# A change to a kernel

A Trainium2 kernel in raw Bass. Each change is traced through the code before it is run; then its result is given, and at the end why.

## The inputs

From the reference program:

~~~python
kernel_name = 'mk_vit_tower_d1_tok_img1024_r4_0c5a11'
~~~

The reference program's inputs, by name, type and shape:

~~~text
x: float32 [16, 3, 96, 96]
L0_tok_weight: float32 [256, 768]
L0_tok_class_token: float32 [1, 1, 256]
L0_tok_pos_embedding: float32 [1, 1, 256]
L0_attn_Wqkv: float32 [256, 768]
L0_attn_Wout: float32 [256, 256]
L0_attn_bout: float32 [256]
L0_ffn_w_q: float32 [256, 512]
L0_ffn_w_k: float32 [256, 512]
L0_ffn_w_gate: float32 [256, 64]
L0_ffn_value_experts: float32 [8, 8, 256, 64]
L0_ffn_output_experts: float32 [8, 8, 64, 256]
~~~

## The kernel

This version passes the check below. Parts that the changes do not touch are left out, as marked.

~~~python
from contextlib import ExitStack
import numpy as np
import concourse.bass as bass
from concourse import mybir
from concourse.alu_op_type import AluOpType as ALU
ACT = mybir.ActivationFunctionType
AX = mybir.AxisListType.X
F32 = mybir.dt.float32
F32R = mybir.dt.float32r
BF16 = mybir.dt.bfloat16
U8 = mybir.dt.uint8
P = 128
B, CH, IMG, PATCH = 16, 3, 96, 16
SIDE = IMG // PATCH
NPATCH = SIDE * SIDE
S = NPATCH + 1
D = 256
KC = D // P
DIN = PATCH * PATCH * CH
DC = DIN // P
T = B * S
GI = 3
G = -(-B // GI)
R = GI * S
RL = -(-R // 16) * 16
TP = G * R
NT = -(-T // P)
HALF = T // 2
NH1, DH1 = 16, 16
PAIRS = NH1 // 2
JP = 4
RT = 2
JS = JP // RT
BI = 4
NB = B // BI
UN = KC * BI
NH2, DH2, NE = 8, 64, 8
C2 = NH2 // 2
OEU = 4
NOU = C2 * NE // OEU
MEU = 2
NMU = C2 * NE // MEU
NMR = 4
TI = [range(t * P // S, (min((t + 1) * P, T) - 1) // S + 1) for t in range(NT)]
TI_MAX = max(len(i) for i in TI)
TROWS = [min(P, T - t * P) for t in range(NT)]
ROUND = 12582912.0
Q_EPS = 1e-5
BIG = 3.0e38
_C = {}
# ... lines 51 to 55 left out
NCONST = _w
def shape_constants():
    c = np.zeros((P, NCONST), np.float32)
    def put(name, a):
        c[:a.shape[0], _C[name][0]:_C[name][0] + a.shape[1]] = a
# ... lines 61 to 76 left out
    put("rank", np.tile(np.arange(NE, 0, -1, dtype=np.float32), (P, 1)))
# ... lines 78 to 84 left out
def bcast(ap, axis, n):
    v = ap.unsqueeze(axis)
    shape = list(v.shape)
    shape[axis] = n
    return v.to_broadcast(shape)
def vit_block(nc, x, tokw, vecs, consts, wqkv, wout, w2, ve, oe, mask_rows, out):
    with ExitStack() as ctx:
        def sem(name):
            return ctx.enter_context(nc.semaphore(name))
        def sbuf(stack, name, shape, dt=F32, side="left"):
            return stack.enter_context(nc.sbuf_tensor(name, shape, dt, side=side))
        cst = sbuf(ctx, "cst", [P, NCONST])
# ... lines 97 to 105 left out
        NVR = 2
# ... lines 107 to 109 left out
        stat6 = sbuf(ctx, "stat6", [R, 2, 6])
        mv = sbuf(ctx, "mv", [R, 2, G, 2])
        lnv = sbuf(ctx, "lnv", [R, 2, G])
        rstd = sbuf(ctx, "rstd", [R, 2, G])
        xhat = sbuf(ctx, "xhat", [R, 2, D])
# ... lines 115 to 127 left out
        NQB = 3
        qb = sbuf(tok, "qb", [R, NQB, DIN], BF16)
        NQT = 4
# ... lines 131 to 189 left out
        NOR, NOE = 4, 2
        def oe_units(name, n, dt):
            return [sbuf(last, f"{name}{u}", [P, OEU, D], dt) for u in n]
# ... lines 193 to 198 left out
        RAW = [0] + [(u - 1) % 2 for u in range(1, NOU)]
        w2s.close()
        NGR = 3
# ... lines 202 to 204 left out
        ps = ctx.enter_context(nc.psum_tensor("ps", [P, 8, 512], F32))
# ... lines 206 to 220 left out
        sm = {n: sem(n) for n in names}
        def cols(name, rows=P):
            a, b = _C[name]
            return cst[0:rows, a:b]
        def images(g):
            return min(GI, B - g * GI)
        def split3(pe, o, lhi, llo, rhi, rlo, start, stop):
            pe.matmul(o, llo, rhi, start=start, stop=False)
            pe.matmul(o, lhi, rlo, start=False, stop=False)
            return pe.matmul(o, lhi, rhi, start=False, stop=stop)
        NV = B // 2
        def qk_set(hf, c):
            return [("qk", hf, c, kind) for kind in range(4)]
        PJ = qk_set(0, 0) + qk_set(0, 1) + [("v", m, 0, 0) for m in range(NV // 2)] + qk_set(1, 0)
        PJ += [("v", m, 0, 0) for m in range(NV // 2, NV)] + qk_set(1, 1)
        NPJ, NEARLY = len(PJ), KC * 4
        PJB = [6, 7, 0, 1] + [2, 3, 4, 5] + [6, 7, 0, 1] + [2, 3, 4, 5] + [6, 7, 0, 1] + [6, 7, 4, 5]
        PJPREV = [max([m for m in range(n) if PJB[m] == PJB[n]], default=-1) for n in range(NPJ)]
        QSTEPS = 5
        def act_reads(n):
            return len([j for j in PJ[:n + 1] if j[0] == "v" or j[3] % 2 == 0])
        def rope_reads(n):
            return QSTEPS * len([j for j in PJ[:n - PJ[n][3] % 2] if j[0] == "qk" and j[3] % 2 == 0]) + 2
        QK2 = [(hf, c, kind) for hf in range(2) for c in range(C2) for kind in "kq"]
        PV_AT = 1
        PVB = [4 + 2 * ((c - 1) % 2) for c in range(C2)]
        NOP = (NB - 1) * BI * S // R
        OPB = [(4 + g // 2, g % 2 * D) if g < NOP else (1, (g - NOP) * D) for g in range(G)]
        D_ORDER = [("turn", 0), ("turn", 1), ("turn", 2), ("gate", 0), ("qk", 0), ("out", 4), ("out", 5),
# ... lines 250 to 253 left out
        GATES = [range(t, min(t + 2, NT)) for t in range(0, NT, 2)]
        LAST = (NE - 1) * NT
        JOBS = [(e, t, 0, NH2) for e in range(NE - 1) for t in range(NT)]
        JOBS += [(NE - 1, t, k, k + NH2 // 2) for k in (0, NH2 // 2) for t in range(NT)]
        NJ = len(JOBS)
        JBANK = [4 + n % 4 for n in range(NJ)]
        JPREV = [max([m for m in range(n) if JBANK[m] == JBANK[n]], default=-1) for n in range(NJ)]
        OE_EARLY = [NT * (NVR + 1) + 3, NT * (NVR + 2) + 3, LAST - 1]
        SOFT = [NT - 1 + NT * g for g in range(G)]
        LAG_MAX, LAG_SUM, LAG_TURN = 1, 4, 8
        TILE_G = [TI[t][-1] // GI for t in range(NT)]
        def soft_at(n, lag):
            return [g for g in range(G) if SOFT[g] + lag == n]
        def turn_at(n):
            return [t for t in range(NT) if SOFT[TILE_G[t]] + LAG_TURN == n]
        def groups_of(t):
            return -(-min((t + 1) * P, T) // R)
        START = [("turn", 0), ("turn", 1), ("total", 0), ("bias", 0), ("turn", 2), ("embed", 0), ("turn", 3), ("embed", 1),
                 ("turn", 4), ("embed", 2), ("turn", 5), ("x", 0), ("embed", 3), ("x", 1), ("embed", 4), ("x", 2),
                 ("embed", 5), ("x", 3), ("job", 0), ("x", 4), ("job", 1), ("x", 5), ("job", 2), ("job", 3)]
        NSTART = len([w for w in START if w[0] == "job"])
        block = ctx.enter_context(nc.Block())
        @block.sync
        def _(sp):
            def x_load(g):
                sp.dma_start(xp[:, g, :], x[g]).then_inc(x_in[g], 16)
            x_load(0)
            sp.dma_start(cst[:, 0:P], consts[:, 0:P]).then_inc(ident_in, 16)
            x_load(1)
            sp.dma_start(tw[:], tokw).then_inc(tokw_in, 16)
            x_load(2)
            x_load(3)
            sp.dma_start(cst[:, P:], consts[:, P:]).then_inc(const_in, 16)
            sp.dma_start(vrow[:], vecs).then_inc(vec_in, 16)
            x_load(4)
# ... lines 289 to 294 left out
            def ve_load(e):
                sp.wait_ge(sm["vehi_ready"], e - NVR + 1)
                sp.wait_ge(sm["velo_ready"], e - NVR + 1)
                sp.dma_start(veraw[:, e % NVR], ve[e]).then_inc(ve_in[e % NVR], 16)
            def oe_load(u):
                before = [v for v in range(u) if RAW[v] == RAW[u]]
                if before:
                    sp.wait_ge(sm["oehi_ready"], before[-1] + 1)
                    sp.wait_ge(sm["oelo_ready"], before[-1] + 1)
                sp.dma_start(oeraw[RAW[u]][:], oe[u]).then_inc(oe_in[u % NOR], 16)
            def mask_load(w):
                if w >= NMR:
                    sp.wait_ge(sm["glo_ready"], MEU * (w - NMR + 1))
                c, e = w * MEU // NE, w * MEU % NE
                for p_ in range(2):
                    r0 = (2 * c + p_) * NE + e
                    sp.dma_start(maskb[p_ * DH2:(p_ + 1) * DH2, w % NMR],
                                 bcast(mask_rows[r0:r0 + MEU], 0, DH2)).then_inc(mask_in[w % NMR], 16)
# ... lines 313 to 339 left out
        def _(pool):
# ... lines 341 to 343 left out
            def qkv_lo(b):
                pool.wait_ge(sm["wqhi_ready"], b + 1)
                pool.tensor_tensor(wqlo[:, b], wqraw[:, b], wqhi[:, b].bitcast(F32),
                                   ALU.subtract).then_inc(sm["wqlo_ready"], 1)
            for g in range(G):
                pool.wait_ge(sm["sq_done"], g + 1)
                s_ = slice(g, g + 1)
                pool.tensor_scalar(msq[:, s_], ssq[:, s_], 1.0 / DIN, 1e-6, ALU.mult, ALU.add).then_inc(sm["msq_ready"], 1)
                pool.wait_ge(sm["msq_ready"], g + 1)
                pool.tensor_tensor(rrms[:, s_], msq[:, s_], half_neg[0:R, 0:1], ALU.pow).then_inc(sm["rrms_ready"], 1)
            pool.wait_ge(const_in, 16)
            pool.tensor_copy(gate_sel[:], bcast(cols("hsel", NH2 * NE), 2, DH2)).then_inc(sm["pool_setup"], 1)
            def w2_lo(n):
                pool.wait_ge(sm["w2hi_ready"], n + 1)
                part = slice(n % 2 * W2C // 2, (n % 2 + 1) * W2C // 2)
                pool.tensor_tensor(w2lo[:, n // 2, part], w2raw[:, n // 2, part], w2hi[:, n // 2, part].bitcast(F32),
                                   ALU.subtract).then_inc(sm["w2lo_ready"], 1)
            def rstd_of(which, g):
                pool.wait_ge(sm["lnv_ready"], which * G + g + 1)
                pool.tensor_tensor(rstd[:, which, g:g + 1], lnv[:, which, g:g + 1], half_neg[0:R, 0:1],
                                   ALU.pow).then_inc(sm["rstd_ready"], 1)
            rstd_of(0, 0)
            rstd_of(0, 1)
            for g in range(G - 1):
                pool.wait_ge(sm["xhat_ready"], g + 1 if g + 2 < G else G)
                qkv_lo(g)
                if g + 2 < G:
                    rstd_of(0, g + 2)
            pool.wait_ge(sm["x1lo_ready"], G)
            for g in range(G):
                pool.tensor_tensor(h[:, g], h[:, g], biasb[:, 1], ALU.add).then_inc(sm["h0b_ready"], 1)
            for n in range(4):
                pool.wait_ge(sm["den_ps"], max(n - 1, 0) + 1)
                w2_lo(n)
            def ve_lo(e):
                if e >= NVR:
                    pool.wait_ge(sm["ve_ps"], NT * (e - NVR + 1))
                pool.wait_ge(sm["vehi_ready"], e + 1)
                pool.tensor_tensor(velo[:, e % NVR], veraw[:, e % NVR], vehi[:, e % NVR].bitcast(F32),
                                   ALU.subtract).then_inc(sm["velo_ready"], 1)
# ... lines 384 to 391 left out
            def less_max(g):
                k, n = g % 2, C2 * images(g)
                pool.wait_ge(sm["sc_ready"], g + 1)
                pool.tensor_tensor(sc[:, k, 0:n], sc[:, k, 0:n], bcast(mx2[:, k, 0:n], 2, S),
                                   ALU.subtract).then_inc(sm["sub_ready"], 1)
            def probabilities(g):
                k, ni = g % 2, images(g)
                n = C2 * ni
                pool.wait_ge(sm["rs_ready"], g + 1)
                pool.tensor_tensor(prob[:, :, g * R:g * R + ni * S].rearrange("p c (i s) -> p c i s", s=S),
                                   pe2[:, k, 0:n].rearrange("p (c i) s -> p c i s", c=C2),
                                   bcast(rs2[:, k, 0:n].rearrange("p (c i) -> p c i", c=C2), 3, S),
                                   ALU.mult).then_inc(sm["p2_ready"], 1)
            def oe_lo(u):
                pool.wait_ge(sm["oehi_ready"], u + 1)
                pool.tensor_tensor(oelo[u % NOR][:], oeraw[RAW[u]][:], oehi[u % NOR][:].bitcast(F32),
                                   ALU.subtract).then_inc(sm["oelo_ready"], 1)
# ... lines 409 to 424 left out
        def _(act):
            def square(g):
                act.wait_ge(x_in[g], 16)
                if g >= 2:
                    act.wait_ge(sm["sq_done"], g - 1)
                act.activation(sqjunk[:, g % 2], xp[0:R, g], ACT.Square,
                               accum_out=ssq[:, g:g + 1]).then_inc(sm["sq_done"], 1)
            def round_up(g):
                act.wait_ge(sm["qpar"], g + 1)
                act.activation(xp[0:R, g], xp[0:R, g], ACT.Copy, bias=ROUND,
                               scale=qsc[:, g:g + 1]).then_inc(sm["yround_ready"], 1)
            def quantised_T(g):
                act.wait_ge(sm["qT_ps"], g + 1)
                if g >= NQT:
                    act.wait_ge(sm["proj_ps"], g - NQT + 1)
                src = ps[:, g % 2, :].bitcast(BF16)[:, 0:DC * (R + 1)].rearrange("p (c t) -> p c t", c=DC)
                act.activation(qT[:, g % NQT, :, 0:R], src[:, :, 0:R], ACT.Copy).then_inc(sm["qT2_sb"], 1)
            def x1_hi(g):
                act.wait_ge(sm["x1T_ps"], g + 1)
                act.activation(x1hi[:, :, g * R:(g + 1) * R],
                               ps[:, 4 + g % 2, 0:KC * R].rearrange("p (c t) -> p c t", c=KC),
                               ACT.Copy).then_inc(sm["x1hi_ready"], 1)
            def wq_hi(b):
                act.wait_ge(wqkv_in, 16)
                act.activation(wqhi[:, b], wqraw[:, b], ACT.Copy).then_inc(sm["wqhi_ready"], 1)
            def w2_hi(n):
                part = slice(n % 2 * W2C // 2, (n % 2 + 1) * W2C // 2)
                act.wait_ge(w2_in, 16)
                act.activation(w2hi[:, n // 2, part], w2raw[:, n // 2, part], ACT.Copy).then_inc(sm["w2hi_ready"], 1)
            def proj_read(n):
                what, a, c, kind = PJ[n]
# ... lines 456 to 476 left out
            def bias_rows():
                act.wait_ge(sm["bias_ps"], 1)
                act.activation(biasb[:], ps[0:R, 7, :].rearrange("p (a d) -> p a d", a=2),
                               ACT.Copy).then_inc(sm["bias_sb"], 1)
            square(0)
            round_up(0)
# ... lines 483 to 489 left out
            act.wait_ge(sm["tern_pre"], 1)
            act.activation(tern[:], tw[:], ACT.Copy, bias=-ROUND).then_inc(sm["tern_ready"], 1)
            round_up(2)
            square(5)
# ... lines 494 to 511 left out
            def x1_pairs(hf):
                tc, im = slice(hf * HALF, (hf + 1) * HALF), slice(hf * B // 2, (hf + 1) * B // 2)
                for once, twice in ((x1hi, x1hi2), (x1lo, x1lo2)):
                    src = once[:, :, tc].bitcast(F32).rearrange("p c (i s) -> p c i s", s=S)
                    for p_ in range(2):
                        act.activation(twice[:, :, im, p_], src, ACT.Copy).then_inc(sm["x1_twice"], 1)
            def exps(b, kind):
                if kind == 0 and b >= 2:
                    act.wait_ge(sm["pv_ps"], b - 1)
                if kind == 1 and b >= 1:
                    act.wait_ge(sm["den_ps"], b)
                for t in range(2):
                    act.wait_ge(sm["s_ps"], 4 * b + 2 * kind + t + 1)
                    src = ps[0:2 * S, 2 * t:2 * t + 2, 0:KC * 2 * JS * S]
                    if kind == 0:
                        dst = en[:, b % 2, t].rearrange("p r c i j s -> p r (c i j s)")
                    else:
                        src = src.rearrange("p r (c x) -> p r c x", c=KC)
                        dst = ed[:, :, :, 2 * t:2 * t + 2].rearrange("p r c i j s -> p r c (i j s)")
                    act.activation(dst, src, ACT.Exp, scale=DH1 ** -0.5).then_inc(sm["exp_ready"], 1)
            for n in range(NPJ):
                proj_read(n)
                if n == 2:
                    x1_pairs(0)
                elif n == 6:
                    x1_pairs(1)
            def ve_hi(e):
                act.wait_ge(ve_in[e % NVR], 16 * (e // NVR + 1))
                if e >= NVR:
                    act.wait_ge(sm["ve_ps"], NT * (e - NVR + 1))
                act.activation(vehi[:, e % NVR], veraw[:, e % NVR], ACT.Copy).then_inc(sm["vehi_ready"], 1)
            for b in range(NB):
                exps(b, 0)
                exps(b, 1)
                if b < NVR:
                    ve_hi(b)
            def x2_hi(g):
                act.wait_ge(sm["x2T_ps"], g + 1)
                src = ps[:, 2 + g % 2, 0:2 * KC * R].rearrange("p (a c t) -> p a c t", a=2, c=KC)
                act.activation(h1T[:, :, g * R:(g + 1) * R], src[:, 1], ACT.Copy)
                act.activation(x2hi[:, :, g * R:(g + 1) * R], src[:, 0], ACT.Copy).then_inc(sm["x2hi_ready"], 1)
            def exp_gate(t):
                act.wait_ge(sm["gate_ps"], t + 1)
                act.activation(ez[0:TROWS[t], t], ps[0:TROWS[t], t % 2, 0:NH2 * NE], ACT.Exp,
                               scale=-1.0).then_inc(sm["ez_ready"], 1)
            def qk2_evac(n):
                hf, c, kind = QK2[n]
                act.wait_ge(sm["qk2_ps"], n + 1)
                src, col = ps[:, 4 + n % 4, 0:HALF], slice(hf * HALF, (hf + 1) * HALF)
                if kind == "k":
                    act.activation(k2[:, c, col], src, ACT.Copy).then_inc(sm["qk2_ready"], 1)
                else:
                    for p_ in range(2):
                        ins = act.activation(q2[:, c, 8 * hf:8 * hf + 8, p_], src.rearrange("p (i s) -> p i s", s=S),
                                             ACT.Copy, scale=cols("par")[:, 2 + p_:3 + p_])
                    ins.then_inc(sm["qk2_ready"], 1)
            for kind, n in D_ORDER:
                if kind == "turn":
                    x2_hi(n)
                elif kind == "gate":
                    exp_gate(n)
                elif kind == "qk":
                    qk2_evac(n)
            def first_expert(g):
                act.wait_ge(sm["ve_ps"], g + 1)
                act.activation(v2[0:TROWS[g], g].rearrange("p a b -> p (a b)"), ps[0:TROWS[g], 4 + g % 4, :],
                               ACT.Copy).then_inc(sm["sel0_ready"], 1)
            def exp2(g):
                act.wait_ge(sm["sub_ready"], g + 1)
                if g >= 2:
                    act.wait_ge(sm["p2_ready"], g - 1)
                n = C2 * images(g)
                act.activation(pe2[:, g % 2, 0:n], sc[:, g % 2, 0:n], ACT.Exp).then_inc(sm["e2_ready"], 1)
            def gmT_evac(g):
                act.wait_ge(sm["gmT_ps"], g + 1)
                act.activation(gmThi[:, g * P:g * P + TROWS[g]], ps[0:NH2 * NE, g % 2, 0:TROWS[g]],
                               ACT.Copy).then_inc(sm["gmThi_ready"], 1)
            def spread_p(t):
                m = TROWS[t]
                act.wait_ge(sm["pt_ps"], t + 1)
                src = ps[0:m, t % 2, 0:NH2 * S].rearrange("p (h s) -> p h s", h=NH2)
                for j in range(len(TI[t])):
                    ins = act.activation(ptb[0:m, t, :, j], src, ACT.Copy,
                                         scale=cols("blk", m)[:, t * TI_MAX + j:t * TI_MAX + j + 1])
                ins.then_inc(sm["ptb_ready"], 1)
            def oe_hi(u):
                act.wait_ge(oe_in[u % NOR], 16 * (u // NOR + 1))
                if u >= NOR:
                    act.wait_ge(sm["main_ps"], OEU * (u - NOR + 1))
                act.activation(oehi[u % NOR][:], oeraw[RAW[u]][:], ACT.Copy).then_inc(sm["oehi_ready"], 1)
            for g in range(NT):
                first_expert(g)
                gmT_evac(g)
            ve_hi(NVR)
            for n in range(2 * C2):
                c, hf = n // 2, n % 2
                act.wait_ge(sm["gateb_ps"], n + 1)
                act.activation(gateb[:, c, hf * HALF:(hf + 1) * HALF], ps[:, hf, 0:HALF],
                               ACT.Copy).then_inc(sm["gateb_ready"], 1)
            for n in range(NT, NJ):
                if n % NT == 0 and n // NT + NVR - 1 in range(NVR + 1, NE):
# ... lines 613 to 619 left out
            def oT_hi(c):
                act.wait_ge(sm["ot_ready"], c)
                if c >= 2:
                    act.wait_ge(sm["glo_ready"], (c - 1) * NE)
                act.activation(oT[:, c % 2, 0], ot[:], ACT.Copy).then_inc(sm["oThi_ready"], 1)
            for u in range(len(OE_EARLY), NOU):
                oe_hi(u)
# ... lines 627 to 629 left out
        def _(dve):
            count = {}
            def step(name, ins):
                count[name] = count.get(name, 0) + 1
                ins.then_inc(sm[name], 1)
                dve.wait_ge(sm[name], count[name])
            def absmax(g):
                dve.wait_ge(x_in[g], 16)
                dve.tensor_reduce(amax[:, g:g + 1], xp[0:R, g], AX, ALU.max,
                                  apply_absolute_value=True).then_inc(sm["amaxed"], 1)
            def quant_scales(groups):
                def each(op):
                    for g in groups:
                        op(slice(g, g + 1)).then_inc(sm["qchain"], 1)
                    count["qchain"] = count.get("qchain", 0) + len(groups)
                    dve.wait_ge(sm["qchain"], count["qchain"])
                dve.wait_ge(sm["rrms_ready"], groups[-1] + 1)
                dve.wait_ge(sm["amaxed"], groups[-1] + 1)
                each(lambda s_: dve.tensor_scalar(amc[:, s_], amax[:, s_], rrms[:, s_], Q_EPS, ALU.mult, ALU.max))
                each(lambda s_: dve.reciprocal(iam[:, s_], amc[:, s_]))
                for g in groups:
                    s_ = slice(g, g + 1)
                    dve.scalar_tensor_tensor(out=qsc[:, s_], in0=rrms[:, s_], scalar=127.0, in1=iam[:, s_],
                                             op0=ALU.mult, op1=ALU.mult).then_inc(sm["qpar"], 1)
            def quantised(g):
                dve.wait_ge(sm["yround_ready"], g + 1)
                if g >= NQB:
                    dve.wait_ge(sm["qT_ps"], g - NQB + 1)
                dve.tensor_scalar(qb[:, g % NQB], xp[0:R, g], ROUND, 127.0, ALU.subtract,
                                  ALU.min).then_inc(sm["qb_ready"], 1)
            def ln_stats(which, g):
                step("lnchain", dve.bn_stats(stat6[:, which], h[:, g]))
                step("lnchain", dve.bn_aggr(mv[:, which, g], stat6[:, which]))
                dve.tensor_scalar(lnv[:, which, g:g + 1], mv[:, which, g, 1:2], 1e-5, None,
                                  ALU.add).then_inc(sm["lnv_ready"], 1)
            def ln_apply(which, g):
                n = which * G + g
                dve.wait_ge(sm["rstd_ready"], n + 1)
                if g >= 2:
                    dve.wait_ge(sm["x2T_ps" if which else "x1T_ps"], g - 1)
                dve.tensor_scalar(xhat[:, g % 2], h[:, g], mv[:, which, g, 0:1], rstd[:, which, g:g + 1],
                                  ALU.subtract, ALU.mult).then_inc(sm["xhat_ready"], 1)
            def embed(g):
                dve.wait_ge(sm["proj_ps"], g + 1)
                if g == 0:
                    dve.wait_ge(sm["bias_sb"], 1)
                    dve.wait_ge(sm["dqs_ready"], 1)
                step("h0_ready", dve.scalar_tensor_tensor(
                    out=h[:, g], in0=ps[0:R, 2 + g % 2, 0:D], scalar=dqs[:, g:g + 1], in1=biasb[:, 0],
                    op0=ALU.mult, op1=ALU.add))
                ln_stats(0, g)
            def x1_lo(g):
                dve.wait_ge(sm["x1hi_ready"], g + 1)
                tc = slice(g * R, (g + 1) * R)
                dve.tensor_tensor(x1lo[:, :, tc], ps[:, 4 + g % 2, 0:KC * R].rearrange("p (c t) -> p c t", c=KC),
                                  x1hi[:, :, tc].bitcast(F32), ALU.subtract).then_inc(sm["x1lo_ready"], 1)
            absmax(0)
            dve.wait_ge(ident_in, 16)
            dve.tensor_copy(ident_bf[:], cols("ident")).then_inc(sm["ident_ready"], 1)
# ... lines 689 to 692 left out
            dve.wait_ge(tokw_in, 16)
            dve.tensor_reduce(small[:, 0:1], tw[:], AX, ALU.add, apply_absolute_value=True).then_inc(sm["wabs"], 1)
            quantised(1)
            dve.wait_ge(sm["tot_ps"], 1)
            step("wscale", dve.tensor_scalar(small[:, 1:2], ps[:, 6, 0:1], 1.0 / (D * DIN), Q_EPS, ALU.mult, ALU.max))
            step("wscale", dve.reciprocal(small[:, 2:3], small[:, 1:2]))
            step("clip_t", dve.tensor_scalar(tw[:], tw[:], small[:, 2:3], 1.0, ALU.mult, ALU.min))
            dve.tensor_scalar(tw[:], tw[:], -1.0, ROUND, ALU.max, ALU.add).then_inc(sm["tern_pre"], 1)
            absmax(2)
            quant_scales([2])
            absmax(3)
            quant_scales([3])
            quantised(2)
            step("wscale", dve.tensor_scalar(small[:, 3:4], small[:, 1:2], 1.0 / 127.0, None, ALU.mult))
            absmax(4)
            absmax(5)
# ... lines 709 to 731 left out
            def rope(hf, c, kinds=(0, 2)):
                im = slice(hf * B // 2, (hf + 1) * B // 2)
                def by_image(a):
                    return a.rearrange("p (i s) -> p i s", s=S)
                def many(ins):
                    ins.then_inc(sm["rope_t"], 1)
                    count["rope_t"] = count.get("rope_t", 0) + 1
                cos, sin = bcast(cols("cos"), 1, B // 2), bcast(cols("sin"), 1, B // 2)
                for kind in kinds:
# ... lines 741 to 745 left out
                    dve.wait_ge(sm["act_read"], act_reads(n))
                    step("rope_t", dve.tensor_tensor(tmp, own, cos, ALU.mult))
                    step("rope_t", dve.tensor_tensor(tmp, tmp, part, ALU.add))
                    dst, par = (krot, 0) if kind else (qrot, 4)
                    for j in range(2):
                        many(dve.tensor_scalar(dst[:, c, im, j], tmp, cols("par")[:, par + j:par + j + 1], None, ALU.mult))
            def causal(b):
                for t in range(2):
                    dve.wait_ge(sm["exp_ready"], 4 * b + t + 1)
                    v = en[:, b % 2, t].rearrange("p r c i j s -> p (r c i j) s")
                    dve.tensor_tensor(v, v, bcast(cols("keep", 2 * S), 1, 2 * KC * JP),
                                      ALU.mult).then_inc(sm["en_ready"], 1)
# ... lines 758 to 765 left out
            def denominators(b):
                if b:
                    dve.wait_ge(sm["yT_ready"], b)
                dve.wait_ge(sm["den_ps"], b + 1)
                dve.reciprocal(rden[:], ps[:, 5 + 2 * (b % 2), 0:UN * S]).then_inc(sm["rden_ready"], 1)
            def normalise(b):
                dve.wait_ge(sm["rden_ready"], b + 1)
                dve.wait_ge(sm["pv_ps"], b + 1)
                dve.tensor_tensor(yT[:, :, b * BI * S:(b + 1) * BI * S],
                                  ps[:, 4 + 2 * (b % 2), 0:UN * S].rearrange("p (c t) -> p c t", c=KC),
                                  rden[:].rearrange("p (c t) -> p c t", c=KC), ALU.mult).then_inc(sm["yT_ready"], 1)
            for b in range(1, NB - 1):
                causal(b)
                denominators(b - 1)
                normalise(b - 1)
            denominators(NB - 2)
            normalise(NB - 2)
            causal(NB - 1)
            def residual(g):
                dve.wait_ge(sm["op_ps"], g // 2 * 2 + 2)
                dve.wait_ge(sm["h0b_ready"], g + 1)
                step("h1_ready", dve.tensor_tensor(
                    h[:, g], h[:, g], ps[0:R, OPB[g][0], OPB[g][1]:OPB[g][1] + D], ALU.add))
                ln_stats(1, g)
            def x2_lo(g):
                dve.wait_ge(sm["x2hi_ready"], g + 1)
                tc = slice(g * R, (g + 1) * R)
                dve.tensor_tensor(x2lo[:, :, tc], ps[:, 2 + g % 2, 0:KC * R].rearrange("p (c t) -> p c t", c=KC),
                                  x2hi[:, :, tc].bitcast(F32), ALU.subtract).then_inc(sm["x2lo_ready"], 1)
            residual(0)
            residual(1)
            ln_apply(1, 0)
            residual(2)
            ln_apply(1, 1)
            x2_lo(0)
            ln_apply(1, 2)
            x2_lo(1)
            x2_lo(2)
            denominators(NB - 1)
            normalise(NB - 1)
            residual(3)
# ... lines 807 to 814 left out
            def gates(tiles):
                m, n, w = TROWS[tiles[0]], len(tiles), slice(tiles[0], tiles[-1] + 1)
                dve.wait_ge(sm["ez_ready"], tiles[-1] + 1)
                def heads(a):
                    return a.rearrange("p t h e -> p (t h) e")
                z, gt, eq, hot = ez[0:m, w], heads(gate[0:m, w]), heads(geq[0:m, 0:n]), heads(onehot[0:m, w])
                top, first = gtop[0:m, w].rearrange("p t h -> p (t h)"), grk[0:m, 0:n].rearrange("p t h -> p (t h)")
                step("gchain", dve.tensor_scalar(z, z, 1.0, None, ALU.add))
                step("gchain", dve.reciprocal(gt.rearrange("p a b -> p (a b)"), z.rearrange("p t x -> p (t x)")))
                step("gchain", dve.tensor_reduce(top, gt, AX, ALU.max))
                step("gchain", dve.tensor_tensor(eq, gt, bcast(top, 2, NE), ALU.is_equal))
                step("gchain", dve.tensor_tensor(eq, eq, bcast(cols("rank", m), 1, n * NH2), ALU.mult))
                step("gchain", dve.tensor_reduce(first, eq, AX, ALU.max))
                step("gchain", dve.tensor_tensor(hot, eq, bcast(first, 2, NE), ALU.is_equal))
                dve.tensor_tensor(heads(gm[0:m, w]), hot, gt, ALU.mult).then_inc(sm["gm_ready"], 1)
            def row_max(g):
                k, n = g % 2, C2 * images(g)
                dve.wait_ge(sm["s2_ps"], g + 1)
                if g >= 2:
                    dve.wait_ge(sm["e2_ready"], g - 1)
                src = ps[0:2 * S, 2 + g % 2, 0:n * S].rearrange("p (u s) -> p u s", s=S)
                step("schain", dve.tensor_tensor(sc[:, k, 0:n], src, bcast(cols("cbias", 2 * S), 1, n), ALU.add))
                dve.tensor_reduce(mx2[:, k, 0:n], sc[:, k, 0:n], AX, ALU.max).then_inc(sm["sc_ready"], 1)
            def row_sum(g):
                k, n = g % 2, C2 * images(g)
                dve.wait_ge(sm["e2_ready"], g + 1)
                if g >= 2:
                    dve.wait_ge(sm["p2_ready"], g - 1)
                step("schain", dve.tensor_reduce(sm2[:, k, 0:n], pe2[:, k, 0:n], AX, ALU.add))
                dve.reciprocal(rs2[:, k, 0:n], sm2[:, k, 0:n]).then_inc(sm["rs_ready"], 1)
            def gate_halves(t):
                dve.wait_ge(sm["gmThi_ready"], t + 1)
                tc, m = slice(t * P, t * P + TROWS[t]), TROWS[t]
                dve.tensor_tensor(gmTlo[:, tc], ps[0:NH2 * NE, t % 2, 0:m], gmThi[:, tc].bitcast(F32),
                                  ALU.subtract).then_inc(sm["gmTlo_ready"], 1)
                dve.tensor_scalar(maskT[:, tc], gmThi[:, tc].bitcast(F32), 0.0, None,
                                  ALU.is_gt).then_inc(sm["maskT_ready"], 1)
            def select(n):
                e, t, h0, h1 = JOBS[n]
                dve.wait_ge(sm["ve_ps"], n + 1)
                if e == 1:
                    dve.wait_ge(sm["sel0_ready"], t + 1)
                else:
                    dve.wait_ge(sm["sel_ready"], n - 2 * NT + 1)
                m = TROWS[t]
                dve.copy_predicated(v2[0:m, t, h0:h1], bcast(onehot[0:m, t, h0:h1, e], 2, DH2),
                                    ps[0:m, JBANK[n], 0:(h1 - h0) * DH2].rearrange("p (a b) -> p a b", b=DH2)).then_inc(
                    sm["sel_ready"], 1)
# ... lines 863 to 887 left out
            def oe_lo(u):
                dve.wait_ge(sm["oehi_ready"], u + 1)
                if u >= NOR:
                    dve.wait_ge(sm["main_ps"], OEU * (u - NOR + 1))
                dve.tensor_tensor(oelo[u % NOR][:], oeraw[RAW[u]][:], oehi[u % NOR][:].bitcast(F32),
                                  ALU.subtract).then_inc(sm["oelo_ready"], 1)
            def by_half(a):
                return a.rearrange("p (a t) -> p a t", a=2)
# ... lines 896 to 917 left out
            for m in range(KC):
                for hf in range(2):
                    dve.wait_ge(sm["acc_done"], 2 * m + hf + 1)
                    dve.tensor_tensor(yo[:, m, hf], ps[:, 2 * m + hf, 0:HALF], h1T[:, m, hf * HALF:(hf + 1) * HALF],
                                      ALU.add).then_inc(sm["out_ready"], 1)
        @block.tensor
        def _(pe):
            def bias_job():
                pe.wait_ge(const_in, 16)
                pe.wait_ge(vec_in, 16)
                for a in range(2):
                    ins = pe.matmul(ps[0:R, 7, a * D:(a + 1) * D], cols("rowsel", 3)[:, a * R:(a + 1) * R], vrow[:],
                                    start=True, stop=True)
                ins.then_inc(sm["bias_ps"], 1)
            def total_job():
                pe.wait_ge(sm["pool_setup"], 2)
                pe.wait_ge(sm["wabs"], 1)
                pe.matmul(ps[:, 6, 0:1], ones[:], small[:, 0:1], start=True, stop=True).then_inc(sm["tot_ps"], 1)
            def qT_there(g):
                pe.wait_ge(sm["qT2_sb"], g + 1)
            def turn_q(g):
                pe.wait_ge(sm["qb_ready"], g + 1)
                if g == 0:
                    pe.wait_ge(sm["ident_ready"], 1)
                if g >= 2:
                    qT_there(g - 2)
                dst = ps[:, g % 2, :].bitcast(BF16)
                for c in range(DC):
                    ins = pe.transpose(dst[:, c * (R + 1):c * (R + 1) + R], qb[:, g % NQB, c * P:(c + 1) * P],
                                       ident_bf[0:R, 0:R])
                ins.then_inc(sm["qT_ps"], 1)
            def embed(g):
                qT_there(g)
                if g == 0:
                    pe.wait_ge(sm["tern_ready"], 1)
                if g >= 2:
                    pe.wait_ge(sm["h0_ready"], g - 1)
                for c in range(DC):
                    ins = pe.matmul(ps[0:R, 2 + g % 2, 0:D], qT[:, g % NQT, c, 0:R], tern[:, c * D:(c + 1) * D],
                                    start=(c == 0), stop=(c == DC - 1))
                ins.then_inc(sm["proj_ps"], 1)
            def turn_x(g):
                pe.wait_ge(sm["xhat_ready"], g + 1)
                if g >= 2:
                    pe.wait_ge(sm["x1lo_ready"], g - 1)
                for c in range(KC):
                    ins = pe.transpose(ps[:, 4 + g % 2, c * R:(c + 1) * R], xhat[:, g % 2, c * P:(c + 1) * P],
                                       cst[0:R, 0:R])
                ins.then_inc(sm["x1T_ps"], 1)
            WB = (0, 2, 1, 3)
            def bank_free(m):
                if PJ[m][0] == "v" or PJ[m][3] % 2 == 0:
                    pe.wait_ge(sm["act_read"], act_reads(m))
                if PJ[m][0] == "qk":
                    pe.wait_ge(sm["rope_t"], rope_reads(m))
# ... lines 973 to 1014 left out
            def scores(b, kind):
# ... lines 1016 to 1022 left out
                for t in range(2):
                    if b + kind:
                        pe.wait_ge(sm["exp_ready"], 4 * b + 2 * kind + t - 1)
                    for ii in range(2):
                        i = b * BI + 2 * t + ii
                        for c in range(KC):
                            o = (c * 2 + ii) * JS * S
                            for r in range(RT):
                                rows = slice(r * P // RT, (r + 1) * P // RT)
                                key = (kun if kind else krot)[rows, c, i].rearrange("p a b -> p (a b)")
                                qry = (qun if kind else qrot)[rows, c, i].rearrange("p a b -> p (a b)")
                                ins = pe.matmul(ps[0:2 * S, 2 * t + r, o:o + JS * S], key, qry, start=True, stop=True)
                    ins.then_inc(sm["s_ps"], 1)
            def attend(b):
# ... lines 1037 to 1041 left out
                for ii in range(BI):
# ... lines 1043 to 1046 left out
                    for c in range(KC):
                        u = c * BI + ii
                        for j in range(JP):
                            vv = vblk[:, b * BI + ii, c * JP + j].rearrange("p a b -> p (a b)")
                            ins = pe.matmul(ps[32 * j:32 * j + 32, 4 + 2 * (b % 2), u * S:(u + 1) * S], vv,
                                            en[:, b % 2, ii // 2, j // JS, c, ii % 2, j % JS], start=True, stop=True)
                ins.then_inc(sm["pv_ps"], 1)
            def denominators(b):
                pe.wait_ge(sm["exp_ready"], 4 * b + 4)
                if b < 2:
                    pe.wait_ge(sm["act_read"], act_reads(NPJ - 1))
                    pe.wait_ge(sm["rope_t"], rope_reads(NPJ - 1))
                if b >= 2:
                    pe.wait_ge(sm["yT_ready"], b - 1)
                for j in range(JP):
                    ins = pe.matmul(ps[32 * j:32 * j + 32, 5 + 2 * (b % 2), 0:UN * S], cols("blk2", 2 * S),
                                    ed[:, j // JS, :, :, j % JS], start=True, stop=True)
                ins.then_inc(sm["den_ps"], 1)
            def out_proj(g):
                if g < NOP:
                    pe.wait_ge(wout_in, 16)
                    pe.wait_ge(sm["yT_ready"], NB - 1)
                else:
                    pe.wait_ge(sm["yT_pad"], 1)
                    pe.wait_ge(sm["yT_ready"], NB)
                o, w = OPB[g]
                for k in range(KC):
                    ins = pe.matmul(ps[0:R, o, w:w + D], yT[:, k, g * R:(g + 1) * R], wo[:, k],
                                    start=(k == 0), stop=(k == KC - 1))
                ins.then_inc(sm["op_ps"], 1)
            def turn_x2(g):
                pe.wait_ge(sm["xhat_ready"], G + g + 1)
                if g >= 2:
                    pe.wait_ge(sm["x2lo_ready"], g - 1)
                else:
                    pe.wait_ge(sm["exp_ready"], 4 * NB)
                for a in range(2):
                    for c in range(KC):
                        src = (h[:, g] if a else xhat[:, g % 2])[:, c * P:(c + 1) * P]
                        o = (a * KC + c) * R
                        ins = pe.transpose(ps[:, 2 + g % 2, o:o + R], src, cst[0:R, 0:R])
                ins.then_inc(sm["x2T_ps"], 1)
            for b in range(NB):
                scores(b, 0)
                if b:
                    denominators(b - 1)
                scores(b, 1)
                if b == NB - 1:
                    out_proj(0)
                    out_proj(1)
                    denominators(b)
                    for g in range(2, NOP):
                        out_proj(g)
                attend(b)
            NQ = NH2 * DH2
            def gate_job(t):
                if t == 1:
                    pe.wait_ge(sm["h1_ready"], G)
                elif t >= 2:
                    pe.wait_ge(sm["ez_ready"], t - 1)
                pe.wait_ge(sm["x2lo_ready"], groups_of(t))
                tc = slice(t * P, t * P + TROWS[t])
                for k in range(KC):
                    ins = split3(pe, ps[0:TROWS[t], t % 2, 0:NH2 * NE], x2hi[:, k, tc], x2lo[:, k, tc],
                                 w2hi[:, k, 2 * NQ:], w2lo[:, k, 2 * NQ:], k == 0, k == KC - 1)
                ins.then_inc(sm["gate_ps"], 1)
            def qk2_job(n):
                hf, c, kind = QK2[n]
                if n == 0:
                    pe.wait_ge(sm["h1_ready"], 2)
                elif n == 1:
                    pe.wait_ge(sm["h1_ready"], NOP)
                elif n < 4:
                    pe.wait_ge(sm["yT_ready"], NB)
                else:
                    pe.wait_ge(sm["qk2_ready"], n - 3)
                base = (NQ if kind == "k" else 0) + c * P
                tc = slice(hf * HALF, (hf + 1) * HALF)
                pe.wait_ge(sm["x2lo_ready"], 3 if hf == 0 else G)
                for k in range(KC):
                    ins = split3(pe, ps[:, 4 + n % 4, 0:HALF], w2hi[:, k, base:base + P], w2lo[:, k, base:base + P],
                                 x2hi[:, k, tc], x2lo[:, k, tc], k == 0, k == KC - 1)
                ins.then_inc(sm["qk2_ps"], 1)
            pe.wait_ge(sm["w2lo_ready"], 4)
            for kind, n in D_ORDER:
                if kind == "turn":
                    if n:
                        turn_x2(n)
                elif kind == "gate":
                    gate_job(n)
                elif kind == "out":
                    out_proj(n)
                else:
                    qk2_job(n)
            def value_job(n):
                e, t, h0, h1 = JOBS[n]
                before = JPREV[n]
                if before < 0:
                    pe.wait_ge(sm["qk2_ready"], 4 * C2 - 4 + n + 1)
                elif before < NT:
                    pe.wait_ge(sm["sel0_ready"], before + 1)
                else:
# ... lines 1149 to 1156 left out
            def turn_gates(t):
                pe.wait_ge(sm["gm_ready"], t // 2 + 1)
                if t < 2:
                    pe.wait_ge(sm["ez_ready"], NT)
                else:
                    pe.wait_ge(sm["gmTlo_ready"], t - 1)
                m = TROWS[t]
                pe.transpose(ps[0:NH2 * NE, t % 2, 0:m], gm[0:m, t].rearrange("p a b -> p (a b)"),
                             cst[0:m, 0:m]).then_inc(sm["gmT_ps"], 1)
            def gate_rows(n):
                c, hf = n // 2, n % 2
                if n < 2:
                    pe.wait_ge(sm["gmTlo_ready"], NT)
                    pe.wait_ge(sm["pool_setup"], 3)
                else:
                    pe.wait_ge(sm["gateb_ready"], n - 1)
                rows, col = gate_sel[:, 2 * c:2 * c + 2].rearrange("p a b -> p (a b)"), slice(hf * HALF, (hf + 1) * HALF)
                pe.matmul(ps[:, hf, 0:HALF], rows, gmTlo[:, col], start=True, stop=False)
                pe.matmul(ps[:, hf, 0:HALF], rows, gmThi[:, col], start=False, stop=True).then_inc(sm["gateb_ps"], 1)
            def scores2(g):
                if g < 2:
# ... lines 1178 to 1190 left out
            def turn_p(t):
                pe.wait_ge(sm["p2_ready"], TILE_G[t] + 1)
                if t < 2:
                    pe.wait_ge(sm["gateb_ready"], 2 * C2)
                else:
                    pe.wait_ge(sm["ptb_ready"], t - 1)
                m = TROWS[t]
                for c in range(C2):
                    ins = pe.transpose(ps[0:m, t % 2, c * 2 * S:(c + 1) * 2 * S], prob[:, c, t * P:t * P + m],
                                       cst[0:2 * S, 0:2 * S])
                ins.then_inc(sm["pt_ps"], 1)
# ... lines 1202 to 1217 left out
            def pair_attention(c):
                o = PVB[c]
                if c < 3:
                    pe.wait_ge(sm["sel_ready"], max(m for m in range(NJ) if JBANK[m] in (o, o + 1)) - NT + 1)
                else:
                    pe.wait_ge(sm["ot_ready"], c - 2)
                pe.wait_ge(sm["v2_ready"], NT if c < C2 // 2 else 2 * NT)
                for t in range(NT):
                    ins = attend2(c, t, o)
                ins.then_inc(sm["pv2_ps"], 1)
            def product(k, m, hf):
                u = k // OEU
                col = slice(m * P, (m + 1) * P)
                return split3(pe, ps[:, 2 * m + hf, 0:HALF], oehi[u % NOR][:, k % OEU, col], oelo[u % NOR][:, k % OEU, col],
                              gx[:, k % NGR, 0, hf], gx[:, k % NGR, 1, hf], k == 0, k == C2 * NE - 1)
            def first_product(hf):
                def operands(m):
                    return ps[:, 2 * m + hf, 0:HALF], slice(m * P, (m + 1) * P)
# ... lines 1236 to 1285 left out
def kernel(**inputs):
# ... lines 1287 to 1312 left out
    args = [nc.dram_tensor(n, a.shape, F32, kind="ExternalInput").ap() for n, a in arrays.items()]
    out = nc.dram_tensor("out", [KC, P, 2, HALF], F32, kind="ExternalOutput").ap()
    mask_rows = nc.dram_tensor("mask_rows", [NH2 * NE, T], mybir.dt.bfloat16, kind="Internal").ap()
# ... lines 1316 to 1320 left out
~~~

## The check

Each version is built for the chip and then run in the instruction-level simulator with its race detector on. The run must end, and the outputs must be finite and agree with the reference within bounds. A version can fail by a data race, a semaphore race, a deadlock, NaN or inf, wrong values, a read of memory that it has not written, or a refusal by the build. The simulator fills memory that was never written with NaN and refuses most reads of bytes that still belong to an earlier tile.

## Change 1, to the kernel above

~~~diff
--- before.py
+++ after.py
@@ -545,6 +545,9 @@
                 exps(b, 1)
                 if b < NVR:
                     ve_hi(b)
+            def residual_out(g):
+                act.wait_ge(sm["op_ps"], g // 2 * 2 + 2)
+                act.activation(h[:, g], ps[0:R, OPB[g][0], OPB[g][1]:OPB[g][1] + D], ACT.Copy).then_inc(sm["h1_ready"], 1)
             def x2_hi(g):
                 act.wait_ge(sm["x2T_ps"], g + 1)
                 src = ps[:, 2 + g % 2, 0:2 * KC * R].rearrange("p (a c t) -> p a c t", a=2, c=KC)
@@ -567,7 +570,17 @@
                     ins.then_inc(sm["qk2_ready"], 1)
             for kind, n in D_ORDER:
                 if kind == "turn":
+                    if n == 0:
+                        for g in range(2):
+                            residual_out(g)
                     x2_hi(n)
+                    if n == 0:
+                        for g in range(2, NOP):
+                            residual_out(g)
+                elif kind == "out":
+                    if n == G - 1:
+                        for g in range(NOP, G):
+                            residual_out(g)
                 elif kind == "gate":
                     exp_gate(n)
                 elif kind == "qk":
@@ -657,8 +670,10 @@
                     dve.wait_ge(sm["qT_ps"], g - NQB + 1)
                 dve.tensor_scalar(qb[:, g % NQB], xp[0:R, g], ROUND, 127.0, ALU.subtract,
                                   ALU.min).then_inc(sm["qb_ready"], 1)
+            def tokens(which, g):
+                return ps[0:R, OPB[g][0], OPB[g][1]:OPB[g][1] + D] if which else h[:, g]
             def ln_stats(which, g):
-                step("lnchain", dve.bn_stats(stat6[:, which], h[:, g]))
+                step("lnchain", dve.bn_stats(stat6[:, which], tokens(which, g)))
                 step("lnchain", dve.bn_aggr(mv[:, which, g], stat6[:, which]))
                 dve.tensor_scalar(lnv[:, which, g:g + 1], mv[:, which, g, 1:2], 1e-5, None,
                                   ALU.add).then_inc(sm["lnv_ready"], 1)
@@ -667,7 +682,7 @@
                 dve.wait_ge(sm["rstd_ready"], n + 1)
                 if g >= 2:
                     dve.wait_ge(sm["x2T_ps" if which else "x1T_ps"], g - 1)
-                dve.tensor_scalar(xhat[:, g % 2], h[:, g], mv[:, which, g, 0:1], rstd[:, which, g:g + 1],
+                dve.tensor_scalar(xhat[:, g % 2], tokens(which, g), mv[:, which, g, 0:1], rstd[:, which, g:g + 1],
                                   ALU.subtract, ALU.mult).then_inc(sm["xhat_ready"], 1)
             def embed(g):
                 dve.wait_ge(sm["proj_ps"], g + 1)
@@ -783,9 +798,6 @@
             causal(NB - 1)
             def residual(g):
                 dve.wait_ge(sm["op_ps"], g // 2 * 2 + 2)
-                dve.wait_ge(sm["h0b_ready"], g + 1)
-                step("h1_ready", dve.tensor_tensor(
-                    h[:, g], h[:, g], ps[0:R, OPB[g][0], OPB[g][1]:OPB[g][1] + D], ALU.add))
                 ln_stats(1, g)
             def x2_lo(g):
                 dve.wait_ge(sm["x2hi_ready"], g + 1)
@@ -1070,12 +1082,15 @@
                     pe.wait_ge(sm["yT_pad"], 1)
                     pe.wait_ge(sm["yT_ready"], NB)
                 o, w = OPB[g]
+                pe.wait_ge(sm["h0b_ready"], g + 1)
+                pe.matmul(ps[0:R, o, w:w + D], cst[0:R, 0:R], h[:, g], start=True, stop=False)
                 for k in range(KC):
                     ins = pe.matmul(ps[0:R, o, w:w + D], yT[:, k, g * R:(g + 1) * R], wo[:, k],
-                                    start=(k == 0), stop=(k == KC - 1))
+                                    start=False, stop=(k == KC - 1))
                 ins.then_inc(sm["op_ps"], 1)
             def turn_x2(g):
                 pe.wait_ge(sm["xhat_ready"], G + g + 1)
+                pe.wait_ge(sm["h1_ready"], g + 1)
                 if g >= 2:
                     pe.wait_ge(sm["x2lo_ready"], g - 1)
                 else:
@@ -1102,6 +1117,7 @@
             def gate_job(t):
                 if t == 1:
                     pe.wait_ge(sm["h1_ready"], G)
+                    pe.wait_ge(sm["xhat_ready"], 2 * G)
                 elif t >= 2:
                     pe.wait_ge(sm["ez_ready"], t - 1)
                 pe.wait_ge(sm["x2lo_ready"], groups_of(t))
@@ -1114,8 +1130,10 @@
                 hf, c, kind = QK2[n]
                 if n == 0:
                     pe.wait_ge(sm["h1_ready"], 2)
+                    pe.wait_ge(sm["xhat_ready"], G + 2)
                 elif n == 1:
                     pe.wait_ge(sm["h1_ready"], NOP)
+                    pe.wait_ge(sm["xhat_ready"], G + NOP)
                 elif n < 4:
                     pe.wait_ge(sm["yT_ready"], NB)
                 else:
~~~

### Trace

1. The hunks, in the diff's order.
   - ACT gains `residual_out(g)`: it waits `op_ps`, copies PSUM `OPB[g]` into `h[:, g]` and increments `h1_ready`.
   - The ACT `D_ORDER` loop calls it for g=0,1 before `x2_hi(0)`, for 2..NOP-1 after it, and for NOP..G-1 at `("out", 5)`.
   - DVE gains `tokens`. `ln_stats(1, g)` and `ln_apply(1, g)` now read PSUM instead of `h`.
   - DVE `residual` loses the `h0b_ready` wait, the add into `h` and the `h1_ready` step.
   - PE `out_proj` gains a wait on `h0b_ready` and an identity matmul of `h[:, g]` with `start=True`. The `yT` matmuls become `start=False`.
   - `turn_x2` waits `h1_ready`. `gate_job(1)` and `qk2_job(0/1)` also wait `xhat_ready`.

2. Numbers: S=37, R=111, G=6, D=256, NB=4, BI=4. NOP = 3*4*37 // 111 = 4. OPB is (4,0), (4,256), (5,0), (5,256), (1,0), (1,256). Two groups therefore share each of banks 4, 5 and 1. `h[:, g]` is 111 by 256, and one output is 256 fp32 columns, half a bank.

3. Does the identity matmul form the right sum? The output is `lhsT.T @ rhs`, with lhsT `cst[0:R, 0:R]`, the same identity slice that `turn_x` uses, so `h[:, g]` lands unchanged. It starts the group, and the two `yT` matmuls accumulate with `stop` on the last. For g=1, `start=True` clears the written-bits of bank 4, including group 0's columns. The Trainium skill's PSUM page says that only bits are cleared and data stays; group 0 has had its last matmul by then, because matmuls complete in program order. Middle trip g=3 in bank 5 and last trip g=5 in bank 1 behave alike. The values are right.

4. Who writes `h[:, g]` before PE reads it? Pool does: `pool.tensor_tensor(h[:, g], h[:, g], biasb[:, 1], ALU.add).then_inc(sm["h0b_ready"], 1)`, and PE waits `h0b_ready >= g + 1`. Pool gates this on `x1lo_ready >= G`, which comes after every first-norm read of `h`. Pool does not depend on `out_proj` there, so no cycle arises. The removed DVE wait has moved to PE, and `op_ps` carries it onward.

5. Can ACT overwrite `h[:, g]` while PE still reads it? `act.wait_ge(sm["op_ps"], g // 2 * 2 + 2)` gives 2, 2, 4, 4, 6, 6. The increment sits on the last matmul of the group, after the identity matmul. The write is ordered. The next reader, `turn_x2(g)`, has the new `pe.wait_ge(sm["h1_ready"], g + 1)`, and ACT increments in the order 0..5. The only printed increments of `h1_ready` are now on ACT.

6. Do the new waits close a cycle? ACT does `residual_out(0)`, `residual_out(1)` after `op_ps` 2, which PE reaches without needing `h1_ready`. `x2_hi(0)` then needs `x2T_ps` 1, which needs `h1_ready` 1 and `xhat_ready` 7. `residual_out(2)`, `residual_out(3)` need `op_ps` 4, which PE issues before `attend(3)`. `x2_hi(1)` needs `turn_x2(1)`, hence `h1_ready` 2, already given. `turn_x2(2)` needs `h1_ready` 3, given before `x2_hi(1)`. At `("out", 5)` ACT needs `op_ps` 6, and PE runs `("out", 4)`, `("out", 5)` after the same prefix. `gate_job(1)` needs `xhat_ready` 12, hence `ln_apply(1, 5)` and `x2T_ps` 4; its place in `D_ORDER` is in lines left out. The printed prefix has no cycle.

7. Are banks 4, 5 and 1 reused too early? `qk2_job(0)` writes bank 4 after `h1_ready` 2 (ACT's reads) and `xhat_ready` 8 (both DVE reads of g=0,1). `qk2_job(1)` writes bank 5 after 4 and 10. `gate_job(1)` writes bank 1 after 6 and 12. All PE writes after the reads are closed.

8. Are the operands legal? `bn_stats` and `tensor_scalar` on DVE each take one PSUM tensor input, which VectorE may read, and ACT may read PSUM and write SBUF. The scalars `mv` and `rstd` lie in SBUF. The rows are 0:R, all written by the matmul with M=111. Legal.

9. Now the two readers of one bank. DVE does `dve.wait_ge(sm["op_ps"], g // 2 * 2 + 2)` and then `dve.bn_stats(stat6[:, which], tokens(which, g))`. ACT does the same wait and then the Copy from the same columns. For g=0 both engines are released by `op_ps` = 2, and both read bank 4, partitions 0-110, columns 0-255. Does any line put one after the other? DVE waits only for `op_ps`, `lnchain`, `rstd_ready` and `x2T_ps` on this path. ACT waits only for `op_ps` before its two copies. `h1_ready` is awaited by PE, not by DVE; `xhat_ready` and `lnv_ready` are awaited by PE and Pool, not by ACT's `residual_out`. So `bn_stats` for g=0 is unordered with the ACT copies for g=0 and g=1.

10. Does read against read count? The Trainium skill's PSUM page states that ScalarE and VectorE reading one bank and quadrant together raise a collision, reads against reads included, whether bytes overlap or not, and that the colliding readers mostly return wrong data. Before the change only DVE read the `out_proj` results in these banks. The surrounding code orders such pairs elsewhere: `x1_lo` and `x2_lo` wait for the ACT half, as `gate_halves` does, although those waits also serve data. Here no wait exists.

11. Do the later groups repeat it? g=2,3: both engines wait `op_ps` 4 on bank 5; ACT's copies come after `x2_hi(0)`, and DVE's `residual(2)` follows `ln_apply(1, 0)`. `x2_hi(0)` requires `xhat_ready` 7, so ACT trails `ln_apply(1, 0)`, but nothing orders it against `residual(2)` on bank 5. Bank 1 with g=4,5 is released to both by `op_ps` 6. Each pair is open.

12. Weighing: sums, `h` ordering and bank reuse are closed, with no printed deadlock. The fault met first is the ACT and DVE reads of bank 4 after `op_ps` reaches 2, unordered on every schedule, though an actual overlap depends on timing. A PSUM bank conflict is forecast. The doubt is whether the detector counts two reads; if it does not, the printed lines support a pass.

Verdict before the run: it fails with a data race (chance of passing: 32 in 100).

### Result

The version failed with a data race.

~~~text
PsumBankConflict: PSUM bank conflict (core 0): Activation READ(ps) and the earlier DVE READ(ps) both use PSUM bank 4, partitions 0-31, and nothing orders them: the earlier instruction is DVE instruction #130 and engine Activation is only synchronized with DVE instructions through #127.
Prior Instruction I-973 : DVE BNStats wait:S[op_ps]>=2 out=[dt.float32@stat6_set+6:[[12, 111], [1, 6]]] in=[dt.float32@ps_set+2048:[[4096, 111], [1, 256]]]  update:S[lnchain]++1
Current Instruction I-503 : ACT Activation wait:S[op_ps]>=2 out=[dt.float32@h_set:[[1536, 111], [1, 256]]] in=[dt.float32@ps_set+2048:[[4096, 111], [1, 256]], 0, 1, 0] func=ActivationFunctionType.Copy  update:S[h1_ready]++1
~~~

## Trying a fix

Step 9 found it: I-973 is `bn_stats` of g=0, I-503 ACT's copy, both at offset 2048 = 4 * 512, bank 4; ACT knows DVE only through #127, not #130. Step 11 covers banks 5 and 1. One wait in `residual` puts each pair's copies first.

~~~diff
--- before.py
+++ after.py
@@ -799,4 +799,5 @@
             def residual(g):
                 dve.wait_ge(sm["op_ps"], g // 2 * 2 + 2)
+                dve.wait_ge(sm["h1_ready"], g // 2 * 2 + 2)
                 ln_stats(1, g)
             def x2_lo(g):
~~~

The counts 2, 4 and 6 cover both ACT copies of banks 4, 5 and 1, so every `bn_stats` and `ln_apply` read follows them. `residual(2)` needs `x2_hi(0)`, hence `xhat_ready` 7, already given; `residual(4)` needs only ACT work that follows PE's prefix to `op_ps` 6. The remaining risk is `gate_job(1)` awaiting `xhat_ready` 12: it deadlocks if the left-out part of `D_ORDER` puts it before turn 3. A pass is more likely. Chance of passing: 73 in 100.

The patched version passed the check.

The run confirms that the wait on `h1_ready` removes the conflict without closing a cycle; the patched version was not run on a chip. The patch cures the fault, giving up any overlap of a pair's ACT copies with its DVE reads. `gate_job(1)` does not deadlock, settling the forecast's guess at left-out lines. The kept `op_ps` wait is now redundant. The forecast for `residual(2)` also rested on where PE calls `turn_x2(0)`, which is in lines left out; the pass shows that it closes no cycle there.

## Why change 1 failed

The rule that decides is in the Trainium skill's PSUM page: two different engines on one bank and 32-partition quadrant collide, reads against reads included. Before the change DVE alone read the `out_proj` results in these banks, so it needed only the wait for PE.

A chip is open to harm where the reads overlap: the page measured PSUM_COLLISION and mostly wrong data for such readers. Whether these two overlap in time is not run.

The trace in hindsight. Step 9 decided it, with step 10 supplying the rule. Checked against the code, one claim is too wide: step 11's "Each pair is open". DVE's `residual(3)` comes after `x2_lo(2)`, which waits `x2hi_ready` 3, and ACT gives that after its copies of g=2,3, so the reads of `residual(3)` on bank 5 are ordered; those of `residual(2)` are not. Step 6 rested partly on left-out lines of `D_ORDER` and said so; it also rested on the place of PE's call of `turn_x2(0)`, which the printed lines do not show, and did not say so. The failing result settles the doubt of step 12: the detector does count two reads. The message does not name step 11's further pairs: `residual(2)` on bank 5 is open in the printed lines, while the order on bank 1 rests on DVE lines left out. The pass of the patched version bears out steps 3 to 7 for that version as a whole: values agree, and no race or deadlock is found. It tests none of the hunks alone.

To carry over. When a change lets a second engine read a PSUM bank that another engine reads, look for an order between the two readers, by a direct wait or through other engines: two reads of one bank and quadrant by ScalarE and VectorE conflict where nothing orders them.
